# A change to a kernel

A Trainium2 kernel in raw Bass. Each change is traced through the code before it is run; then its result is given, and at the end why.

## The inputs

From the reference program:

~~~python
kernel_name = 'mk_hybrid_d1_jaxref_r8_4b864a'
~~~

The reference program's inputs, by name, type and shape:

~~~text
L0_attn_a_hidden_states: float32 [32, 256, 128]
L0_attn_a_Wq: float32 [128, 128]
L0_attn_a_bq: float32 [128]
L0_attn_a_Wk: float32 [128, 128]
L0_attn_a_bk: float32 [128]
L0_attn_a_Wv: float32 [128, 128]
L0_attn_a_bv: float32 [128]
L0_attn_a_rel_bias: float32 [32, 16]
L0_attn_b_qkv_proj: float32 [384, 128]
L0_attn_b_qkv_bias: float32 [384]
L0_attn_b_out_proj: float32 [128, 128]
L0_attn_b_out_bias: float32 [128]
L0_ffn_sg: float32 [352, 128]
L0_ffn_su: float32 [352, 128]
L0_ffn_sd: float32 [128, 352]
L0_ffn_rg: float32 [7, 352, 128]
L0_ffn_ru: float32 [7, 352, 128]
L0_ffn_rd: float32 [7, 128, 352]
L0_ffn_wr: float32 [7, 128]
L0_ffn_rb: float32 [7]
~~~

## The kernel

This version passes the check below. Parts that the changes do not touch are left out, as marked.

~~~python
import numpy as np
import concourse.bass as bass
from concourse import mybir
F32 = mybir.dt.float32
F32R = mybir.dt.float32r
BF16 = mybir.dt.bfloat16
I32 = mybir.dt.int32
U32 = mybir.dt.uint32
ALU = mybir.AluOpType
ACT = mybir.ActivationFunctionType
AX = mybir.AxisListType
P = 128
BATCH, SEQ, D = 32, 256, 128
HEADS, DH = 16, 8
BUCKETS = 32
ROUTED, INNER = 7, 352
CHUNK = 512
TOK = CHUNK // P
TOKENS = BATCH * SEQ
PASSES = TOKENS // CHUNK
GROUPS = HEADS // 4
UNITS = 2 * HEADS
EPS = 1e-5
MAGIC = float(0x5F3759DF)
# ... lines 25 to 31 stand in the diff
Z_RING, PT_RING, NM_RING = 4, 8, 8
DVE_COPIES = (3, 11, 19, 27)
BLOCK = CHUNK
# ... lines 35 to 41 stand in the diff
HIGH_Q, HIGH_K = (0, 1), (0, 2)
C_ID, C_IOTA = 0, P
C_RANK = C_IOTA + 8
C_IDS = C_RANK + 8
C_TAIL = C_IDS + 2 * 2 * TOK
C_HEAD = C_TAIL + TOK
C_KEPT = C_BEFORE = C_HEAD + 4
C_HOT = C_BEFORE + P
# ... lines 50 to 56 stand in the diff
    c[:, C_ID:C_ID + P] = np.eye(P)
    c[:, C_IOTA:C_IOTA + 8] = np.arange(8)
    c[:, C_RANK:C_RANK + 8] = REGION * np.arange(8)
# ... lines 60 to 79 left out
def block_constants():
    c = np.zeros((1, B_ALL), np.float32)
    e = np.arange(8)
    c[0, B_STEP:B_STEP + 16] = BLOCK * np.arange(16)
    c[0, B_UPTO:B_UPTO + 64] = (e[None, :] <= e[:, None]).reshape(-1)
# ... lines 85 to 90 stand in the diff
        self.kind, self.i = kind, i
        self.g = i if kind == "A" else i + PASSES
        self.first = isinstance(i, int) and i == 0
    def count(self, per, n):
        per = per if isinstance(per, dict) else {"A": per, "B": per}
        before = 0 if self.kind == "A" else PASSES * per["A"]
        return self.i * per[self.kind] + (CREDIT + before + n)
    def before(self, per, n=0):
        return self.count(per, -n)
class Block:
# ... lines 101 to 107 stand in the diff
        self.last = isinstance(i, int) and self.number == BLOCKS - 1
    def next(self):
        return Block(self.kind, self.i, self.k + 1)
    def previous(self):
# ... lines 112 to 120 stand in the diff
    "spread": {"sync": 4.0}, "vcopy": {"pool": 0.5},
    "keep": {"pool": 0.7}, "scores": {"pe": 0.45, "dve": 1.0, "act": 1.0}, "probs": {"pe": 0.6, "act": 0.6, "dve": 0.7},
    "mix": {"pe": 1.0, "dve": 0.45}, "context": {"pe": 0.3, "dve": 0.6, "pool": 0.4},
    "bscores": {"pe": 1.0, "dve": 1.4, "act": 0.65}, "bprobs": {"dve": 0.72}, "bmix": {"pe": 1.7, "dve": 0.6},
    "bturn": {"pe": 0.6, "act": 0.6}, "bout": {"pe": 1.25, "dve": 0.7},
    "begin": {"pool": 0.7}, "stats2": {"dve": 1.8}, "newton2": {"pool": 4.0}, "xn2": {"dve": 1.5}, "rows": {"pool": 1.2},
# ... lines 127 to 132 left out
FLOW = ("pe", "act", "dve", "pool", "sync")
# ... lines 134 to 261 left out
    last = UNITS + (LEAD["A"] if lead else 0)
# ... lines 263 to 287 left out
    return eng in WORK[step]
def order(kind, experts, units, head):
    left = {e: [] for e in FLOW}
    needs, tail = {}, {}
# ... lines 292 to 308 left out
    done, free, out = {}, {e: 0.0 for e in FLOW}, {e: [] for e in FLOW}
# ... lines 310 to 333 left out
def run_passes(engine, name, kind, experts, units, head, before=lambda: None, after=lambda: None):
    def run(steps, this, following, ahead):
        before()
        for group, step, n in steps[name]:
            if group == 0:
                experts(this, step, n)
            elif group == 2:
                head(ahead, step, n)
            elif step in ("scores", "probs") and n >= UNITS:
                units(ahead, step, n - UNITS)
            else:
                units(following, step, n)
        after()
# ... lines 347 to 352 left out
def spread(ap, axis, n):
    ap = ap.unsqueeze(axis)
    shape = list(ap.shape)
    shape[axis] = n
    return ap.broadcast_to(shape)
def program(nc, x, w_qk, b_qk, w_vvo, b_rows, rel, w_shared, w_routed, wd, wr, const, bconst, out):
    def sb(name, shape, dt=F32):
        return nc.alloc_sbuf_tensor(name, shape, dt)
    cst = sb("cst", [P, C_KEPT])
    ident = cst[:, C_ID:C_ID + P]
    bcst = sb("bcst", [1, B_ALL])
    before = sb("before", [P, P], BF16)
# ... lines 365 to 399 left out
    h1F = sb("h1F", [P, TOK, D])
    xo = sb("xo", [P, TOK, D])
    xs = sb("xs", [P, 2, TOK, ROW])
# ... lines 403 to 423 left out
    index = sb("index", [P, 2, TOK], I32)
# ... lines 425 to 428 left out
    needed = sb("needed", [1, 8])
    upto = sb("upto", [1, 8, 8])
    ends = sb("ends", [1, 8])
# ... lines 432 to 448 stand in the diff
    flip = probT[:, 1, 0:P]
    before_raw = probT[:, 1, P:2 * P]
    ws_raw = probT[:, 2:4, 0:INNER]
    BANKS = ("S0", "S1", "T0", "T1", "O", "E0", "E1", "Y")
    bank = {n: nc.alloc_psum_tensor(f"bank_{n}", [P, 512], F32) for n in BANKS}
# ... lines 454 to 457 left out
    x2 = nc.dram_tensor("x2", [TOKENS + BLOCK, D], F32).ap()
    regions = nc.dram_tensor("regions", [ROUTED * REGION + BLOCK, ROW], F32).ap()
    w_parts = nc.dram_tensor("w_parts", [2 * ROUTED, P, 2 * INNER], F32).ap()
    sem = nc.alloc_semaphore
    setup_landed, weights_landed = sem("setup_landed"), sem("weights_landed")
    trev_stored, bias_landed = sem("trev_stored"), sem("bias_landed")
    flipped, bias_ready = sem("flipped"), sem("bias_ready")
    setup_dve, setup_pe, setup_pool, spare_rows = sem("setup_dve"), sem("setup_pe"), sem("setup_pool"), sem("spare_rows")
    ws_landed, ws_cut = sem("ws_landed"), sem("ws_cut")
    raw_landed, part_ready, part_stored = sem("raw_landed"), sem("part_ready"), sem("part_stored")
    x_landed, moments1, rstd1, normed1 = sem("x_landed"), sem("moments1"), sem("rstd1"), sem("normed1")
    turned1, xnT_ready, qk_done, qk_high, qk_out = sem("turned1"), sem("xnT_ready"), sem("qk_done"), sem("qk_high"), sem("qk_out")
    v_done, v_out, v_copied = sem("v_done"), sem("v_out"), sem("v_copied")
    spread_landed = [sem(f"spread_landed_{g}") for g in range(GROUPS)]
    kept, scored, biased, exp_done = sem("kept"), sem("scored"), sem("biased"), sem("exp_done")
    transposed, copied_act, copied_dve = sem("transposed"), sem("copied_act"), sem("copied_dve")
    mixed, oT_ready, context_turned, context_out, h1_part = (
        sem("mixed"), sem("oT_ready"), sem("context_turned"), sem("context_out"), sem("h1_part"))
    b_scored, b_biased, b_exp, b_turned = sem("b_scored"), sem("b_biased"), sem("b_exp"), sem("b_turned")
    b_mixed, b_context, ctx_turned, ctxT_ready, b_outed, h1_done = (
        sem("b_mixed"), sem("b_context"), sem("ctx_turned"), sem("ctxT_ready"), sem("b_outed"), sem("h1_done"))
    h1F_ready, moments2, rstd2, normed2 = sem("h1F_ready"), sem("moments2"), sem("rstd2"), sem("normed2")
    rows_ready, turned2, xf_ready, xh_ready, xl_ready = (
        sem("rows_ready"), sem("turned2"), sem("xf_ready"), sem("xh_ready"), sem("xl_ready"))
    logits_done, lg_ready, gap_ready, e2_ready = sem("logits_done"), sem("lg_ready"), sem("gap_ready"), sem("e2_ready")
    marked, ranked, placed, indexed, tallied, scattered = (
        sem("marked"), sem("ranked"), sem("placed"), sem("indexed"), sem("tallied"), sem("scattered"))
    gate_done, th_ready, a_ready, up_done, h_ready = (
        sem("gate_done"), sem("th_ready"), sem("a_ready"), sem("up_done"), sem("h_ready"))
    down_done, summed, ended, xo_ready, stored = sem("down_done"), sem("summed"), sem("ended"), sem("xo_ready"), sem("stored")
# ... lines 488 to 498 stand in the diff
    CONTEXTS = A_ONLY(2 * GROUPS)
    BY_ACT = A_ONLY(UNITS - len(DVE_COPIES))
    BY_DVE = A_ONLY(len(DVE_COPIES))
    passed = {}
    def alone(eng):
        if eng not in passed:
            passed[eng] = sem(f"passed_{len(passed)}")
        eng.sem_inc(passed[eng], 1)
    def landed(p):
        return (p.i + 1) * 16 if p.kind == "A" else (p.i + 1) * 64 + 16 * PASSES
    def scattered_before(p):
        return CLEARED + p.g * (16 * 2 * TOK)
# ... lines 511 to 514 left out
    def wait_copy(eng, p, n):
        back = [m for m in range(UNITS) if copier(m) == copier(n)]
        upto = sum(m <= n for m in back) if n >= 0 else sum(m <= n + UNITS for m in back) - len(back)
# ... lines 518 to 521 left out
    def copy_probs(eng, copy, done, p, n):
        eng.wait_ge(transposed, p.count(A_ONLY(UNITS), n + 1))
        eng.wait_ge(mixed, p.count(CONTEXTS, (n - PT_RING) // 4 + 1))
        copy(probT[:, n % PT_RING, :], bank[f"T{n % 2}"][:, :]).then_inc(done, 1)
# ... lines 526 to 534 stand in the diff
    with nc.Block() as block:
        @block.sync
        def _(sp):
            sp.sem_inc(stored, 16)
# ... lines 539 to 546 left out
            sp.dma_start(bcst[:, :], bconst).then_inc(setup_landed, 16)
            def load(p):
                sp.wait_ge(normed1, p.before(1))
                sp.wait_ge(kept, p.before(1))
                if p.kind == "A":
                    src = x[bass.ds(p.i * CHUNK, CHUNK), :].rearrange("(t p) d -> p t d", p=P)
# ... lines 553 to 559 stand in the diff
                if step == "load" and not (p.kind == "A" and p.first):
                    load(p)
                elif step == "spread":
# ... lines 563 to 566 left out
                    for c in range(4):
                        for m, (dst, high) in enumerate(((qx, HIGH_Q), (kx, HIGH_K))):
                            src = (qk_hi if c in high else qk_lo)[32 * n:32 * n + 32, m, :]
                            sp.dma_start(dst[c:P:4, n, :].bitcast(F32), src.bitcast(F32)).then_inc(spread_landed[n], 16)
            def experts(p, step, n):
                if step == "raw":
                    sp.wait_ge(part_ready, p.count(A_ONLY(2), 0))
                    sp.dma_start(raw[:, :], w_routed[bass.ds(p.i, 1), :, :].rearrange("a p c -> (a p) c")
                                 ).then_inc(raw_landed, 16)
                elif step == "lay":
                    sp.wait_ge(part_ready, p.count(A_ONLY(2), 2))
                    sp.dma_start(w_parts[bass.ds(p.i, 1), :, :].rearrange("a p c -> (a p) c"),
# ... lines 579 to 586 left out
            sp.dma_start(bc[:, 0:width], bass.AP(b_rows.tensor, b_rows.offset, [[0, P], [1, width]])
                         ).then_inc(weights_landed, 16)
            sp.dma_start(router[:, 0:7], wr).then_inc(weights_landed, 16)
            sp.dma_start(wds[:, :, :], wd[ROUTED]).then_inc(weights_landed, 16)
# ... lines 591 to 594 left out
            skewed = bass.AP(trev_dram.tensor, trev_dram.offset, [[1, P], [512, HEADS], [1, 3 * P]])
            sp.dma_start(bias_a, skewed).then_inc(bias_landed, 16)
            for kind in "AB":
                run_passes(sp, "sync", kind, experts, units, head)
                layer = "AB".index(kind)
                sp.wait_ge(table_ready, layer + 1)
                sp.wait_ge(scattered, CLEARED + (layer + 1) * PASSES * 16 * 2 * TOK)
                sp.wait_ge(part_stored, 16 + 16 * 2 * ROUTED)
                for e in range(ROUTED):
                    at_row = sp.value_load(tails[0:1, e:e + 1], min_val=0, max_val=ROUTED * REGION - BLOCK)
# ... lines 605 to 627 stand in the diff
            for s in (kept, rstd1, rstd2, v_copied, h1_part, h1F_ready, rows_ready, xh_ready, xl_ready, part_ready):
                pool.sem_inc(s, CREDIT)
            steps = [0]
# ... lines 631 to 635 left out
            def then(instruction):
                mark_step(instruction)
                settle()
# ... lines 639 to 642 left out
            def rstd(k, done):
                v, yy, a, b = (rs[:, k, m, :] for m in range(4))
                then(pool.tensor_scalar(v, moments[:, k, :, 1], EPS, None, ALU.add))
                then(pool.tensor_scalar(yy.bitcast(I32), v.bitcast(I32), -0.5, MAGIC, ALU.mult, ALU.add))
                for m in range(NEWTON):
                    then(pool.tensor_tensor(a, yy, yy, ALU.mult))
                    then(pool.tensor_tensor(b, a, v, ALU.mult))
                    then(pool.tensor_scalar(a, b, -0.5, 1.5, ALU.mult, ALU.add))
                    last = pool.tensor_tensor(yy, yy, a, ALU.mult)
                    if m < NEWTON - 1:
                        then(last)
                last.then_inc(done, 1)
            def head(p, step, n):
                if step == "newton1":
                    pool.wait_ge(moments1, p.count(1, 1))
                    pool.wait_ge(normed1, p.before(1))
                    alone(pool)
# ... lines 660 to 675 left out
            def units(p, step, n):
                if step == "keep":
                    pool.wait_ge(x_landed, landed(p))
# ... lines 679 to 685 left out
                elif step == "context":
# ... lines 687 to 691 left out
                    pool.tensor_tensor(dst, dst, ctxt[:, n % 2, :, :], ALU.add).then_inc(h1_part, 1)
            def experts(p, step, n):
# ... lines 694 to 706 left out
                elif step == "rows":
# ... lines 708 to 712 left out
                    pool.tensor_scalar(ids[:, :, :], ids[:, :, :], float(CHUNK if p.kind == "A" else 4 * TOK), None, ALU.add
                                       ).then_inc(rows_ready, 1)
                elif step == "cut2":
                    if n == 0:
                        pool.wait_ge(xf_ready, p.count(1, 1))
                        pool.wait_ge(up_done, p.before(NT))
                        alone(pool)
                        pool.tensor_copy(xh[:, :], xf[:, :]).then_inc(xh_ready, 1)
                    else:
                        pool.wait_ge(xh_ready, p.count(1, 1))
                        alone(pool)
                        pool.tensor_tensor(xl[:, :], xf[:, :], xh[:, :].bitcast(F32), ALU.subtract).then_inc(xl_ready, 1)
                elif step == "scatter":
                    k, t = n // TOK, n % TOK
                    if n == 0:
# ... lines 728 to 730 left out
                        alone(pool)
                    pool.indirect_dma_start(
                        out=regions[:, :], out_offset=bass.IndirectOffsetOnAxis(ap=index[:, k, t:t + 1], axis=0),
                        in_=xs[:, k, t, :], in_offset=None).then_inc(scattered, 16)
                elif step == "part":
                    if n == 0:
                        pool.wait_ge(raw_landed, p.i * 16 + 16)
                        pool.wait_ge(part_stored, p.i * 16 + 16)
                        alone(pool)
                        pool.tensor_copy(part[:, 0, :], raw[:, :]).then_inc(part_ready, 1)
                    else:
                        pool.wait_ge(part_ready, p.count(A_ONLY(2), 1))
                        alone(pool)
                        pool.tensor_tensor(part[:, 1, :], raw[:, :], part[:, 0, :].bitcast(F32), ALU.subtract
# ... lines 745 to 774 stand in the diff
            pool.tensor_tensor(ws[:, :, 1, :], ws_raw, ws[:, :, 0, :].bitcast(F32), ALU.subtract).then_inc(ws_cut, 1)
            pool.wait_ge(weights_landed, 6 * 16)
            for kind in "AB":
                layer = "AB".index(kind)
# ... lines 779 to 784 stand in the diff
        def _(act):
            for s in (exp_done, copied_act, xnT_ready, qk_high, b_exp, ctxT_ready, xf_ready, e2_ready, th_ready, summed,
                      xbh_ready, b_th, y_ready):
                act.sem_inc(s, CREDIT)
            def head(p, step, n):
                half = "AB".index(p.kind)
                if step == "turn1":
                    act.wait_ge(turned1, p.count(1, 1))
                    act.wait_ge(v_done, p.before(1))
                    act.activation(xnT[:, :], bank["E0"][:, :], ACT.Copy).then_inc(xnT_ready, 1)
                elif step == "qk" and p.kind == "A":
# ... lines 796 to 799 left out
                    act.activation(qk_hi[:, n, :], bank[("E1", "E0")[n]][:, :], ACT.Identity, bias=bcol[:, half, n:n + 1]
                                   ).then_inc(qk_high, 1)
                elif step == "qk":
                    act.wait_ge(qk_done, p.count(2, n + 1))
                    act.wait_ge(b_scored, p.before(B_ONLY(GROUPS)))
                    if n == 0:
                        act.activation(qb[:, :], bank["E1"][:, :], ACT.Identity, bias=bcol[:, half, 0:1]).then_inc(qk_out, 1)
                    else:
                        for h in range(4):
                            src = bank["E0"][:, :].rearrange("p (t j m) -> p t j m", t=TOK, j=4)
# ... lines 810 to 828 left out
            def experts(p, step, n):
# ... lines 830 to 837 left out
                elif step == "gate":
                    lo, hi = TILES[n]
                    act.wait_ge(gate_done, p.count(NT, n + 1))
                    act.wait_ge(h_ready, p.count(NT, n - 1))
                    act.activation(th[0:hi - lo, n % 2, :], bank["E0"][0:hi - lo, :], ACT.Tanh, scale=0.5).then_inc(th_ready, 1)
# ... lines 843 to 854 left out
            def gate_of(b, n):
                lo, hi = TILES[n]
# ... lines 857 to 859 left out
                act.activation(th[0:hi - lo, k % 2, :], pair(k)[0][0:hi - lo, :], ACT.Tanh, scale=0.5).then_inc(b_th, 1)
            def high_of(b):
                act.wait_ge(x_turned, b.count(1, 1))
                act.wait_ge(b_up, b.count(NT, -NT))
                act.activation(xbh[b.k % 2][:, :], bank["E0"][:, :], ACT.Copy).then_inc(xbh_ready, 1)
            def sum_of(b):
                act.wait_ge(b_down, b.count(NT, NT))
                act.wait_ge(y_turned, b.count(1, 0))
                act.activation(y[:, :], bank["Y"][:, :], ACT.Copy).then_inc(y_ready, 1)
# ... lines 869 to 890 left out
        def _(dve):
# ... lines 892 to 898 left out
            dve.memset(tail[:, :, :], 0.0).then_inc(setup_dve, 1)
# ... lines 900 to 904 left out
            for half in range(2):
                dve.tensor_scalar(bcol[:, half, 0:1], bcol[:, half, 0:1], SCALE, None, ALU.mult).then_inc(setup_dve, 1)
                dve.tensor_scalar(proj[:, half, 0, :], proj[:, half, 0, :], SCALE, None, ALU.mult).then_inc(setup_dve, 1)
            dve.tensor_scalar(kcol[:, :], cst[:, C_HEAD:C_HEAD + 4], bcol[:, 1, 1:2], None, ALU.mult).then_inc(setup_dve, 1)
# ... lines 909 to 915 left out
            def then(instruction):
                mark_step(instruction)
                settle()
# ... lines 919 to 922 left out
            def moments_of(source, k, done):
# ... lines 924 to 928 left out
                last.then_inc(done, 1)
            def normalise(source, dst, k, done):
# ... lines 931 to 933 left out
                last.then_inc(done, 1)
            def head(p, step, n):
                if step == "stats1":
                    dve.wait_ge(x_landed, landed(p))
# ... lines 938 to 943 left out
                elif step == "qk":
# ... lines 945 to 950 left out
                    dve.scalar_tensor_tensor(out=qk_lo[:, n, :], in0=bank[("E1", "E0")[n]][:, :], scalar=bcol[:, half, n:n + 1],
                                             in1=qk_hi[:, n, :].bitcast(F32), op0=ALU.add, op1=ALU.subtract).then_inc(qk_out, 1)
                elif step == "v":
# ... lines 954 to 956 left out
                    dve.tensor_tensor(vnew[:, :, :], bank["E1"][:, :].rearrange("p (t d) -> p t d", t=TOK),
                                      spread(bc[:, m * P:(m + 1) * P], 1, TOK), ALU.add).then_inc(v_out, 1)
            def units(p, step, n):
# ... lines 960 to 977 left out
                elif step == "context":
# ... lines 979 to 982 left out
                    dve.tensor_tensor(ctxt[:, n % 2, :, :].rearrange("p t (j d) -> p (t j) d", d=DH), o[:, :, 0:DH],
                                      spread(rec[:, 0:8], 2, DH), ALU.mult).then_inc(context_out, 1)
                elif step == "bscores":
# ... lines 986 to 989 left out
                    dve.tensor_tensor(z[:, n, :].rearrange("p (h m) -> p h m", m=32), sc,
                                      spread(maxb[:, n, :], 2, 32), ALU.subtract).then_inc(b_biased, 1)
# ... lines 992 to 995 left out
                elif step == "bmix":
# ... lines 997 to 1000 left out
                    dve.tensor_tensor(ctxb[:, n, :].rearrange("p (h d) -> p h d", d=DH), o[:, :, 0:DH],
                                      spread(rec[:, :], 2, DH), ALU.mult).then_inc(b_context, 1)
                elif step == "bout":
# ... lines 1004 to 1006 left out
                    dve.tensor_tensor(h1[:, :, :], h1[:, :, :], o, ALU.add).then_inc(h1_done, 1)
            def route(p, n):
# ... lines 1009 to 1025 left out
                else:
                    dve.wait_ge(ranked, p.before(1))
                    dve.tensor_tensor(mark[:, :, :], hot2[:, 0, :, :], hot2[:, 1, :, :], ALU.add).then_inc(marked, 1)
            def experts(p, step, n):
# ... lines 1030 to 1045 left out
                elif step == "share":
# ... lines 1047 to 1056 left out
                    else:
# ... lines 1058 to 1060 left out
                        dve.tensor_scalar(xs[:, :, :, D], share[:, 1:3, :], 0.5, None, ALU.mult).then_inc(weighed, 1)
                elif step == "rank":
                    if n == 0:
                        dve.wait_ge(ranked, p.count(1, 1))
                        dve.tensor_tensor(place[:, :, :], bank["Y"][:, 0:8 * TOK].rearrange("p (t e) -> p t e", t=TOK),
                                          spread(cst[:, C_RANK:C_RANK + 8], 1, TOK), ALU.add).then_inc(placed, 1)
# ... lines 1067 to 1079 left out
                    else:
                        settle()
                        dve.tensor_tensor(so_far[:, :], so_far[:, :], in_pass[:, :], ALU.add).then_inc(tallied, 1)
                elif step == "gate":
                    lo, hi = TILES[n]
                    dve.wait_ge(th_ready, p.count(NT, n + 1))
                    a = th[0:hi - lo, n % 2, :]
                    dve.scalar_tensor_tensor(out=a, in0=a, scalar=1.0, in1=bank["E0"][0:hi - lo, :], op0=ALU.add,
                                             op1=ALU.mult).then_inc(a_ready, 1)
                elif step == "up":
                    lo, hi = TILES[n]
# ... lines 1091 to 1093 left out
                    dve.tensor_tensor(hid[0:hi - lo, n, :], th[0:hi - lo, n % 2, :], bank["E1"][0:hi - lo, :], ALU.mult
                                      ).then_inc(h_ready, 1)
                elif step == "end":
# ... lines 1097 to 1099 left out
                    dve.tensor_tensor(xo[:, :, :], bank["Y"][:, :].rearrange("p (t d) -> p t d", t=TOK), h1F[:, :, :], ALU.add
                                      ).then_inc(xo_ready, 1)
            def make_table(layer):
                dve.wait_ge(counted, layer + 1)
                count_afresh()
                then(dve.tensor_copy(found[:, :], bank["Y"][0:1, 0:8]))
                then(dve.tensor_tensor(steps16[:, :, :], spread(found[:, :], 2, 16), spread(bcst[:, B_STEP:B_STEP + 16], 1, 8),
                                       ALU.is_gt))
                then(dve.tensor_reduce(needed[:, :], steps16[:, :, :], AX.X, ALU.add))
                then(dve.tensor_tensor(upto[:, :, :], spread(needed[:, :], 1, 8),
                                       bcst[:, B_UPTO:B_UPTO + 64].rearrange("p (a b) -> p a b", a=8), ALU.mult))
                then(dve.tensor_reduce(ends[:, :], upto[:, :, :], AX.X, ALU.add))
                then(dve.tensor_tensor(past[:, :, :], spread(bcst[:, B_NUMBER:B_NUMBER + BLOCKS], 2, ROUTED),
# ... lines 1113 to 1125 stand in the diff
                dve.tensor_tensor(tails[:, :], found[:, :], bcst[:, B_BASE:B_BASE + 8], ALU.add).then_inc(table_ready, 1)
            def low_of(b):
                dve.wait_ge(xbh_ready, b.count(1, 1))
                dve.wait_ge(b_up, b.count(NT, -NT))
                dve.tensor_tensor(xbl[b.k % 2][:, :], bank["E0"][:, :], xbh[b.k % 2][:, :].bitcast(F32), ALU.subtract
                                  ).then_inc(xbl_ready, 1)
            def tile_of(b, n):
                lo, hi = TILES[n]
                k = NT * b.k + n
                gate, up = pair(k)
                a = th[0:hi - lo, k % 2, :]
                dve.wait_ge(b_th, b.count(NT, n + 1))
                dve.scalar_tensor_tensor(out=a, in0=a, scalar=1.0, in1=gate[0:hi - lo, :], op0=ALU.add, op1=ALU.mult
                                         ).then_inc(b_a, 1)
                dve.wait_ge(b_a, b.count(NT, n + 1))
                dve.wait_ge(b_up, b.count(NT, n + 1))
                dve.wait_ge(b_down, b.count(NT, n + 1 - NT))
# ... lines 1143 to 1151 stand in the diff
                tile_of(b, 0)
                if not b.last:
                    low_of(b.next())
                tile_of(b, 1)
                if not b.opens:
# ... lines 1157 to 1165 left out
        def _(pe):
            for s in (turned1, qk_done, v_done, scored, transposed, mixed, context_turned, b_scored, b_mixed, ctx_turned,
                      b_outed, turned2, logits_done, ranked, gate_done, up_done, down_done, ended, x_turned, b_gate, b_up,
                      b_down, y_turned):
# ... lines 1170 to 1173 left out
            pe.wait_ge(setup_pool, 2)
# ... lines 1175 to 1182 left out
            def turn(name, source, done):
                for t in range(TOK):
                    last = pe.transpose(bank[name][:, t * P:(t + 1) * P], source[:, t, 0:D], ident)
                last.then_inc(done, 1)
# ... lines 1187 to 1210 left out
            def units(p, step, n):
                if step == "scores":
# ... lines 1213 to 1218 left out
                    for t in range(2):
                        lo = b * SEQ + t * P
# ... lines 1221 to 1290 left out
            def experts(p, step, n):
# ... lines 1292 to 1302 left out
                elif step == "rank":
# ... lines 1304 to 1306 left out
                    last = pe.matmul(bank["Y"][:, 0:8 * TOK], ones[:, :], spread(so_far[:, :], 1, TOK), start=False, stop=False)
                    for t in range(TOK - 1):
                        last = pe.matmul(bank["Y"][:, 8 * (t + 1):8 * TOK], ones[:, :], spread(mark[:, t, :], 1, TOK - 1 - t),
                                         start=False, stop=(t == TOK - 2))
                    last.then_inc(ranked, 1)
                elif step == "gate":
                    lo, hi = TILES[n]
# ... lines 1314 to 1318 left out
                    product(bank["E0"][0:hi - lo, :], ws[:, 0, :, :], lo, hi, xh[:, :], xl[:, :]).then_inc(gate_done, 1)
                elif step == "up":
                    lo, hi = TILES[n]
# ... lines 1322 to 1326 left out
                    product(bank["E1"][0:hi - lo, :], ws[:, 1, :, :], lo, hi, xh[:, :], xl[:, :]).then_inc(up_done, 1)
                elif step == "down":
                    pe.wait_ge(h_ready, p.count(NT, NT))
                    pe.wait_ge(placed, p.count(1, 1))
                    for m, (lo, hi) in enumerate(TILES):
                        last = pe.matmul(bank["Y"][:, :], wds[0:hi - lo, m, :], hid[0:hi - lo, m, :], start=(m == 0),
                                         stop=(m == NT - 1))
                    last.then_inc(down_done, 1)
                elif step == "end":
                    pe.wait_ge(summed, p.count(1, 1))
                    for t in range(TOK):
# ... lines 1338 to 1351 stand in the diff
                x_hi, x_lo = xbh[b.k % 2][:, :], xbl[b.k % 2][:, :]
                product(gate[0:hi - lo, :], w[:, 0, :, :], lo, hi, x_hi, x_lo).then_inc(b_gate, 1)
                pe.wait_ge(b_h, b.count(NT, n - 1))
                product(up[0:hi - lo, :], w[:, 1, :, :], lo, hi, x_hi, x_lo).then_inc(b_up, 1)
            def down(b, n):
                lo, hi = TILES[n]
                pe.wait_ge(b_h, b.count(NT, n + 1))
                if n == 0:
                    pe.wait_ge(y_ready, b.count(1, 0))
                pe.matmul(bank["Y"][:, :], wdb[b.k % RING][0:hi - lo, n, :], hid[0:hi - lo, n, :], start=(n == 0),
                          stop=(n == NT - 1)).then_inc(b_down, 1)
            def turn_out(b):
                pe.wait_ge(y_ready, b.count(1, 1))
                pe.wait_ge(y_out, b.count(1, 0))
                for t in range(TOK):
                    last = pe.transpose(bank["E1"][:, t * P:(t + 1) * P], y[:, t * P:(t + 1) * P], ident)
                last.then_inc(y_turned, 1)
            def block_of(b):
                if b.opens:
                    turn_in(b)
                gate_and_up(b, 0)
                if not b.last:
                    turn_in(b.next())
                if not b.opens:
                    down(b.previous(), 2)
                gate_and_up(b, 1)
                if not b.opens:
# ... lines 1379 to 1385 left out
            for kind in "AB":
                layer = "AB".index(kind)
                run_passes(pe, "pe", kind, experts, units, head)
                pe.wait_ge(tallied, CREDIT + PASSES * (layer + 1))
                pe.wait_ge(xo_ready, CREDIT + PASSES * (layer + 1))
# ... lines 1391 to 1421 left out
~~~

## The check

Each version is built for the chip and then run in the instruction-level simulator with its race detector on. The run must end, and the outputs must be finite and agree with the reference within bounds. A version can fail by a data race, a semaphore race, a deadlock, NaN or inf, wrong values, a read of memory that it has not written, or a refusal by the build. The simulator fills memory that was never written with NaN and refuses most reads of bytes that still belong to an earlier tile. The race detector takes semaphore waits and drains, with what follows from them, as order. Queue order serves between TensorE's matmuls and transposes, except in the row-tile case below; on another engine it does not order a compute instruction's write after an earlier compute instruction's read, whatever the distance. It also counts as data races, when nothing orders them, two engines on one PSUM bank and 32-partition quadrant, reads included; two matmuls from different row tiles of one tiling mode into one bank and quadrant; and two Pool instructions in which different Q7 cores both read or both write the same 16 partitions, the cores being counted from each operand's start partition. A wait on an engine's compute instruction covers its earlier compute instructions. Most reads of SBUF or PSUM bytes last written under another tensor's name are refused, padding included.

## Change 1, to the kernel above

~~~diff
--- before.py
+++ after.py
@@ -25,7 +25,7 @@
 NEWTON = 3
 FAR = 3.0e38
 CREDIT = 8
-ADDED, CLEARED = 128, 64
+ADDED, CLEARED = 32, 64
 TILES = ((0, P), (P, 2 * P), (2 * P, INNER))
 NT = len(TILES)
 LEAD = {"A": 4, "B": 0}
@@ -35,7 +35,7 @@
 REGION = TOKENS + BLOCK
 BLOCKS = 2 * TOKENS // BLOCK + ROUTED - 1
 ROW = D + 2
-ROUND, RING = 6, 3
+ROUND, RING, ROW_RING, Y_RING = 6, 3, 6, 3
 VW = DH + 1
 SLOTS = 7
 SCALE = float(DH) ** -0.5
@@ -50,7 +50,8 @@
 C_FLIP = C_HOT + 512
 C_ALL = C_FLIP + P
 B_STEP, B_UPTO, B_NUMBER, B_ROWS, B_BASE = 0, 16, 80, 80 + BLOCKS, 80 + 2 * BLOCKS
-B_ALL = B_BASE + 8
+B_PAST = B_BASE + 8
+B_ALL = B_PAST + 4 * BLOCKS
 def constants():
     c = np.zeros((P, C_ALL), np.float32)
     p = np.arange(P)
@@ -85,6 +86,12 @@
     c[0, B_NUMBER:B_NUMBER + BLOCKS] = np.arange(BLOCKS)
     c[0, B_ROWS:B_ROWS + BLOCKS] = BLOCK * np.arange(BLOCKS)
     c[0, B_BASE:B_BASE + 8] = REGION * e
+    for layer in range(2):
+        for back in range(1, 3):
+            for b in range(BLOCKS):
+                r = (b - back) % Y_RING
+                rounds = layer * len(range(r, BLOCKS, Y_RING)) + len(range(r, max(b - back + 1, 0), Y_RING))
+                c[0, B_PAST + (2 * layer + back - 1) * BLOCKS + b] = ADDED + 64 * rounds
     return c
 class Pass:
     def __init__(self, kind, i):
@@ -101,7 +108,6 @@
     def __init__(self, kind, i, k):
         self.layer, self.k = "AB".index(kind), k
         self.number = i * ROUND + k
-        self.turn = i * (ROUND // RING) + k // RING
         self.g = self.number + BLOCKS * self.layer
         self.kind, self.i = kind, i
         self.opens = isinstance(i, int) and self.number == 0
@@ -112,9 +118,10 @@
         return Block(self.kind, self.i, self.k - 1)
     def count(self, per, n):
         return self.g * per + (CREDIT + n)
-    def landed(self, n):
-        full = len(range(self.k % RING, BLOCKS, RING)) * self.layer
-        return self.turn * (16 * n) + 16 * n * (full + 1)
+    def landed(self, ring, n):
+        full = len(range(self.k % ring, BLOCKS, ring)) * self.layer
+        turn = self.i * (ROUND // ring) + self.k // ring
+        return turn * (16 * n) + 16 * n * (full + 1)
 WORK = {
     "load": {"sync": 3.0}, "stats1": {"dve": 1.8}, "newton1": {"pool": 4.0}, "xn1": {"dve": 1.5},
     "turn1": {"pe": 0.6, "act": 0.6}, "qk": {"pe": 0.95, "act": 0.7, "dve": 0.7}, "v": {"pe": 1.25, "dve": 0.7},
@@ -432,17 +439,18 @@
     past = sb("past", [1, BLOCKS, ROUTED])
     gone = sb("gone", [1, BLOCKS, ROUTED])
     expert = sb("expert", [1, 2, BLOCKS])
+    gone_by = sb("gone_by", [1, BLOCKS])
     begins = sb("begins", [1, 2, BLOCKS])
-    table = sb("table", [1, 2, BLOCKS], I32)
+    table = sb("table", [1, 4, BLOCKS], I32)
     tails = sb("tails", [1, 8], I32)
     tail = sb("tail", [P, TOK, ROW])
-    rows = [sb(f"rows{k}", [P, TOK, ROW]) for k in range(3)]
+    rows = [sb(f"rows{k}", [P, TOK, ROW]) for k in range(ROW_RING)]
     wb = [sb(f"wb{k}", [P, 2, 2, INNER], F32R) for k in range(3)]
     wdb = [sb(f"wdb{k}", [P, NT, P]) for k in range(3)]
     xbh = [sb(f"xbh{k}", [P, CHUNK], F32R) for k in range(2)]
     xbl = [sb(f"xbl{k}", [P, CHUNK], F32R) for k in range(2)]
     y = sb("y", [P, CHUNK])
-    yrows = [sb(f"yrows{k}", [P, TOK, D]) for k in range(2)]
+    yrows = [sb(f"yrows{k}", [P, TOK, D]) for k in range(Y_RING)]
     trev = z[0:HEADS, 2, :]
     relb = z[0:BUCKETS, 3, 0:HEADS]
     hot = probT[0:BUCKETS, 0, 0:512]
@@ -488,11 +496,12 @@
     weighed = sem("weighed")
     vstep, pstep = sem("vstep"), sem("pstep")
     counted, table_ready, tail_landed = sem("counted"), sem("table_ready"), sem("tail_landed")
-    row_landed = [sem(f"row_landed_{k}") for k in range(3)]
+    row_landed = [sem(f"row_landed_{k}") for k in range(ROW_RING)]
     w_landed = [sem(f"w_landed_{k}") for k in range(3)]
     x_turned, xbh_ready, xbl_ready = sem("x_turned"), sem("xbh_ready"), sem("xbl_ready")
     b_gate, b_th, b_a, b_up, b_h, b_down = sem("b_gate"), sem("b_th"), sem("b_a"), sem("b_up"), sem("b_h"), sem("b_down")
-    y_ready, y_turned, y_out, added = sem("y_ready"), sem("y_turned"), sem("y_out"), sem("added")
+    y_ready, y_turned, y_out = sem("y_ready"), sem("y_turned"), sem("y_out")
+    added = [sem(f"added_{k}") for k in range(Y_RING)]
     A_ONLY = lambda n: {"A": n, "B": 0}
     B_ONLY = lambda n: {"A": 0, "B": n}
     V_COPIES = {"A": GROUPS, "B": 1}
@@ -526,9 +535,16 @@
     def positions(dram, i, j):
         v = dram[0:TOKENS, :].rearrange("(l c t j) d -> j l c t d", l=BATCH, c=PASSES, t=TOK)[j]
         return v[:, bass.ds(i, 1), :, :].rearrange("l a t d -> l (a t) d")
+    def wait_added(eng, b, back):
+        if not (isinstance(b.g, int) and b.g < back * Y_RING):
+            eng.wait_ge(added[b.k % Y_RING], b.landed(Y_RING, 4) + (ADDED - 64 * back))
+    def all_added(eng, layers):
+        for r in range(Y_RING):
+            eng.wait_ge(added[r], ADDED + 64 * layers * len(range(r, BLOCKS, Y_RING)))
     def blocks(engine, kind, run):
-        run(Block(kind, 0, 0))
-        with engine.Fori(0, (BLOCKS - 2) // ROUND) as i:
+        for k in range(1 + ROUND):
+            run(Block(kind, 0, k))
+        with engine.Fori(1, (BLOCKS - 2) // ROUND) as i:
             for k in range(1, 1 + ROUND):
                 run(Block(kind, i, k))
         run(Block(kind, (BLOCKS - 2) // ROUND, 1))
@@ -553,7 +569,7 @@
                     sp.dma_start(xin[:, :, :], src).then_inc(x_landed, 16)
                     return
                 if p.first:
-                    sp.wait_ge(added, ADDED + 64 * BLOCKS)
+                    all_added(sp, 1)
                 for j in range(4):
                     sp.dma_start(xin[32 * j:32 * j + 32, :, :], positions(x2, p.i, j)).then_inc(x_landed, 16)
             def head(p, step, n):
@@ -605,23 +621,33 @@
                     sp.dma_start(regions[bass.ds(at_row, BLOCK), :].rearrange("(p t) d -> p t d", t=TOK), tail[:, :, :]
                                  ).then_inc(tail_landed, 16)
                 sp.wait_ge(tail_landed, 16 * ROUTED * (layer + 1))
-                def fetch(b):
-                    r = b.k % 3
-                    sp.wait_ge(x_turned, b.count(1, -2))
-                    sp.wait_ge(y_out, b.count(1, -2))
-                    if not (b.opens and b.layer == 0):
-                        sp.wait_ge(added, b.g * 64 + (ADDED - 128))
-                    e = sp.value_load(table[0:1, 0, bass.ds(b.number, 1)], min_val=0, max_val=ROUTED - 1)
+                def fetch_rows(b):
+                    r = b.k % ROW_RING
+                    wait_added(sp, b, ROW_RING // Y_RING)
+                    alone(sp)
+                    sp.wait_ge(x_turned, b.count(1, 1 - ROW_RING))
+                    sp.wait_ge(y_out, b.count(1, 1 - ROW_RING))
+                    alone(sp)
                     row = sp.value_load(table[0:1, 1, bass.ds(b.number, 1)], min_val=0, max_val=ROUTED * REGION)
                     sp.dma_start(rows[r][:, :, :], regions[bass.ds(row, BLOCK), :].rearrange("(p t) d -> p t d", t=TOK)
                                  ).then_inc(row_landed[r], 16)
+                def fetch_weights(b):
+                    r = b.k % RING
                     sp.wait_ge(b_down, b.count(NT, -2 * NT))
+                    alone(sp)
+                    e = sp.value_load(table[0:1, 0, bass.ds(b.number, 1)], min_val=0, max_val=ROUTED - 1)
                     sp.dma_start(wb[r][:, :, :, :].rearrange("p u s c -> p u (s c)").bitcast(F32),
                                  w_parts[bass.ds(e * 2, 2), :, :].rearrange("u p c -> p u c")).then_inc(w_landed[r], 16)
                     sp.dma_start(wdb[r][:, :, :].rearrange("p n h -> p (n h)"),
                                  wd[bass.ds(e, 1), :, :, :].rearrange("a p n h -> (a p) (n h)")).then_inc(w_landed[r], 16)
+                def fetch(b):
+                    if b.opens:
+                        fetch_rows(b)
+                    if not b.last:
+                        fetch_rows(b.next())
+                    fetch_weights(b)
                 blocks(sp, kind, fetch)
-            sp.wait_ge(added, ADDED + 64 * 2 * BLOCKS)
+            all_added(sp, 2)
             sp.wait_ge(stored, 16 * (1 + PASSES + 4 * PASSES))
         @block.gpsimd
         def _(pool):
@@ -745,30 +771,34 @@
                                            ).then_inc(part_ready, 1)
             def add(b):
                 pool.wait_ge(y_out, b.count(1, 1))
-                pool.wait_ge(added, b.g * 64 + ADDED)
                 alone(pool)
+                for back in range(1, 3):
+                    past_it = pool.value_load(table[0:1, 1 + back, bass.ds(b.number, 1)], min_val=ADDED,
+                                              max_val=ADDED + 64 * 2 * BLOCKS)
+                    pool.wait_ge(added[(b.k - back) % Y_RING], past_it)
+                    alone(pool)
                 dram = x2 if b.layer == 0 else out
                 for t in range(TOK):
                     pool.indirect_dma_start(
-                        out=dram, out_offset=bass.IndirectOffsetOnAxis(ap=rows[b.k % RING][:, t, D + 1:D + 2].bitcast(I32), axis=0),
-                        in_=yrows[b.k % 2][:, t, :], in_offset=None, compute_op=ALU.add).then_inc(added, 16)
+                        out=dram, out_offset=bass.IndirectOffsetOnAxis(ap=rows[b.k % ROW_RING][:, t, D + 1:D + 2].bitcast(I32), axis=0),
+                        in_=yrows[b.k % Y_RING][:, t, :], in_offset=None, compute_op=ALU.add).then_inc(added[b.k % Y_RING], 16)
             pool.wait_ge(setup_landed, 6 * 16)
             pool.wait_ge(setup_dve, 6)
             pool.tensor_copy(tail[:, :, D + 1:D + 2].bitcast(I32), cst[:, C_TAIL:C_TAIL + TOK].unsqueeze(2)).then_inc(setup_pool, 1)
             pool.memset(ones[:, :], 1.0).then_inc(setup_pool, 1)
             pool.wait_ge(setup_pool, 2)
             pool.tensor_scalar(index[:, 0, :], tail[:, :, D + 1].bitcast(I32), float(ROUTED * REGION - TOKENS), None, ALU.add
-                               ).then_inc(spare_rows, 1)
-            pool.wait_ge(spare_rows, 1)
+                               ).then_inc(setup_pool, 1)
+            pool.wait_ge(setup_pool, 3)
             for t in range(TOK):
                 pool.indirect_dma_start(
                     out=regions[:, :], out_offset=bass.IndirectOffsetOnAxis(ap=index[:, 0, t:t + 1], axis=0),
                     in_=tail[:, t, :], in_offset=None).then_inc(scattered, 16)
-            for dram in (x2, out):
-                for t in range(TOK):
-                    pool.indirect_dma_start(
-                        out=dram, out_offset=bass.IndirectOffsetOnAxis(ap=tail[:, t, D + 1:D + 2].bitcast(I32), axis=0),
-                        in_=tail[:, t, 0:D], in_offset=None).then_inc(added, 16)
+            for n, done in enumerate(added + added + [spare_rows, spare_rows]):
+                t = n % TOK
+                pool.indirect_dma_start(
+                    out=(x2, out)[n // TOK], out_offset=bass.IndirectOffsetOnAxis(ap=tail[:, t, D + 1:D + 2].bitcast(I32), axis=0),
+                    in_=tail[:, t, 0:D], in_offset=None).then_inc(done, 16)
             pool.wait_ge(ws_landed, 16)
             pool.tensor_copy(ws[:, :, 0, :], ws_raw).then_inc(ws_cut, 1)
             pool.wait_ge(ws_cut, 1)
@@ -779,6 +809,9 @@
                 first_id = C_IDS + layer * 2 * TOK
                 pool.tensor_copy(ids[:, :, :], cst[:, first_id:first_id + 2 * TOK].rearrange("p (k t) -> p k t", k=2))
                 run_passes(pool, "pool", kind, experts, units, head, count_afresh, settle)
+                pool.wait_ge(spare_rows, 32)
+                for r in range(Y_RING):
+                    pool.wait_ge(added[r], ADDED)
                 pool.wait_ge(stored, 16 * (1 + PASSES) if kind == "A" else 16 * (1 + PASSES + 4 * PASSES))
                 blocks(pool, kind, add)
         @block.scalar
@@ -1113,13 +1146,21 @@
                                        spread(ends[:, 0:ROUTED], 1, BLOCKS), ALU.is_ge))
                 then(dve.tensor_tensor(gone[:, :, :], past[:, :, :], spread(needed[:, 0:ROUTED], 1, BLOCKS), ALU.mult))
                 then(dve.tensor_reduce(expert[:, 0, :], past[:, :, :], AX.X, ALU.add))
-                then(dve.tensor_reduce(begins[:, 0, :], gone[:, :, :], AX.X, ALU.add))
-                then(dve.scalar_tensor_tensor(out=begins[:, 1, :], in0=begins[:, 0, :], scalar=-float(BLOCK),
+                then(dve.tensor_reduce(gone_by[:, :], gone[:, :, :], AX.X, ALU.add))
+                then(dve.scalar_tensor_tensor(out=begins[:, 1, :], in0=gone_by[:, :], scalar=-float(BLOCK),
                                               in1=bcst[:, B_ROWS:B_ROWS + BLOCKS], op0=ALU.mult, op1=ALU.add))
                 then(dve.scalar_tensor_tensor(out=begins[:, 0, :], in0=expert[:, 0, :], scalar=float(REGION),
                                               in1=begins[:, 1, :], op0=ALU.mult, op1=ALU.add))
                 then(dve.tensor_scalar(expert[:, 1, :], expert[:, 0, :], float(ROUTED - 1), None, ALU.min))
                 then(dve.tensor_scalar(begins[:, 1, :], begins[:, 0, :], float(ROUTED * REGION), None, ALU.min))
+                for back in range(1, 3):
+                    lo = B_PAST + (2 * layer + back - 1) * BLOCKS
+                    number = bcst[:, B_NUMBER:B_NUMBER + BLOCKS]
+                    then(dve.scalar_tensor_tensor(out=begins[:, 0, :], in0=gone_by[:, :], scalar=float(back - 1), in1=number,
+                                                  op0=ALU.add, op1=ALU.is_lt))
+                    then(dve.scalar_tensor_tensor(out=begins[:, 0, :], in0=begins[:, 0, :], scalar=-64.0,
+                                                  in1=bcst[:, lo:lo + BLOCKS], op0=ALU.mult, op1=ALU.add))
+                    then(dve.tensor_copy(table[:, 1 + back, :], begins[:, 0, :]))
                 then(dve.tensor_copy(table[:, 0, :], expert[:, 1, :]))
                 then(dve.tensor_copy(table[:, 1, :], begins[:, 1, :]))
                 then(dve.memset(so_far[:, :], 0.0))
@@ -1143,9 +1184,9 @@
                 dve.tensor_tensor(hid[0:hi - lo, n, :], a, up[0:hi - lo, :], ALU.mult).then_inc(b_h, 1)
             def rows_of(b):
                 dve.wait_ge(y_turned, b.count(1, 1))
-                dve.wait_ge(added, b.g * 64 + (ADDED - 64))
-                dve.tensor_tensor(yrows[b.k % 2][:, :, :], bank["E1"][:, :].rearrange("p (t d) -> p t d", t=TOK),
-                                  spread(rows[b.k % RING][:, :, D], 2, D), ALU.mult).then_inc(y_out, 1)
+                wait_added(dve, b, 1)
+                dve.tensor_tensor(yrows[b.k % Y_RING][:, :, :], bank["E1"][:, :].rearrange("p (t d) -> p t d", t=TOK),
+                                  spread(rows[b.k % ROW_RING][:, :, D], 2, D), ALU.mult).then_inc(y_out, 1)
             def block_of(b):
                 if b.opens:
                     low_of(b)
@@ -1338,14 +1379,14 @@
                         last = pe.transpose(bank["Y"][:, t * P:(t + 1) * P], total[:, t * P:(t + 1) * P], ident)
                     last.then_inc(ended, 1)
             def turn_in(b):
-                pe.wait_ge(row_landed[b.k % RING], b.landed(1))
+                pe.wait_ge(row_landed[b.k % ROW_RING], b.landed(ROW_RING, 1))
                 pe.wait_ge(xbl_ready, b.count(1, 0))
-                turn("E0", rows[b.k % RING], x_turned)
+                turn("E0", rows[b.k % ROW_RING], x_turned)
             def gate_and_up(b, n):
                 lo, hi = TILES[n]
                 gate, up = pair(NT * b.k + n)
                 if n == 0:
-                    pe.wait_ge(w_landed[b.k % RING], b.landed(2))
+                    pe.wait_ge(w_landed[b.k % RING], b.landed(RING, 2))
                     pe.wait_ge(xbl_ready, b.count(1, 1))
                 pe.wait_ge(b_a, b.count(NT, n - 1))
                 w = wb[b.k % RING]
~~~

### Trace

1. The hunks, in order.
 - `ADDED` goes from 128 to 32. `ROW_RING = 6` and `Y_RING = 3` are new.
 - `bcst` gains `B_PAST`, 4*38 floats.
 - `Block.turn` is removed and `landed` takes a ring.
 - `gone_by` is new, `table` has 4 rows, `rows` has 6 buffers and `yrows` has 3.
 - `row_landed` has 6 semaphores, and `added` becomes 3 semaphores.
 - `wait_added` and `all_added` are new, and `blocks` unrolls 0..6.
 - `fetch` splits into rows (one block ahead) and weights.
 - `add` waits on values loaded from `table`.
 - The spare-row setup shares its increments over `added` and `spare_rows`.
 - Pool waits for the setup before its blocks.
 - `make_table` writes `table` rows 2 and 3.
 - `rows_of`, `turn_in` and `gate_and_up` are re-indexed.

2. Block walk. `BLOCKS` = 2*8192/512+7-1 = 38, and (38-2)//6 = 6. Static blocks are 0..6, the loop i=1..5 with k=1..6 gives 7..36, and the last is i=6, k=1, number 37. Each block occurs once. `number` = 6i+k, so `b.k % 3` and `b.k % 6` are true ring indices, and `Block(5,7)` is 37 with turn 6, the same as `Block(6,1)`.

3. Setup counts. `added + added + [spare_rows, spare_rows]` has 8 entries, so `n // TOK` is 0 four times and 1 four times. Each `added[r]` gets 32 = `ADDED`, and `spare_rows` gets 32. Pool waits for both before `blocks`. The third `setup_pool` increment follows a wait on 2, so PE's `wait_ge(setup_pool, 2)` still has one meaning.

4. Is `yrows` reused too early? For b=3, `landed(3,4)` is 64+64 and `wait_added(dve,b,1)` adds 32-64, giving 96 = 32+64, which is block 0 complete. Blocks 0..2 skip the wait. In layer 1, block 0 needs 32+64*13, and ring 0 has blocks 0,3,...,36, thirteen of them. Rings 1 and 2 have 13 and 12. At most one block per ring is in flight, so every waited value is a complete multiple and no later increment can substitute for an earlier one.

5. Is `rows` overwritten early? Block 7 takes `rows[1]`. `wait_added(sp,b,2)` gives 64*(7//3)+64+(32-128) = 96, which is block 1 on ring 1 complete, including the DMA that reads its offsets. `x_turned` and `y_out` at `count(1,-5)` cover block 1 as well. At the layer change `rows[0]` was last used by block 36, beyond those counts. There `all_added(sp, 1)` before the first B load covers it.

6. Can the early fetch deadlock? `fetch(b)` first fetches rows of b+1, needing block b-5 added. `y_out` of b-5 needs rows and weights of blocks around b-4, fetched earlier. `fetch_weights(b)` needs the downs of b-3. Neither wait points forward. Left-out PE and DVE lines delay `turn_out` by about a block, which leaves several blocks of slack.

7. Table operands. `gone_by` is written by `tensor_reduce` before its reads. `begins[:, 0, :]` is reused only after the `min` has read it, each instruction being wrapped in `then`. The in-place `scalar_tensor_tensor` runs on one partition with every operand starting at 0. Pool loads `table` after `y_out`, which follows SP's wait on `table_ready` through rows and PE. Layer 1 rewrites `table` only after `all_added(sp, 1)` has let B loads start.

8. Values in `table` rows 2 and 3. The constant for block b and back is "block b-back complete". DVE subtracts 64 where `gone_by + back - 1 < number`, that is where b-back is not before the first block of b's expert. For b=0, back 1: ring 2, no rounds, 0<0 is false, value 32. For b=1, back 1: 32+64, 0<1 is true, value 32, so block 0 of the same expert is not awaited. Across an expert change the full value remains. The premise is that blocks of one expert name different destination rows. For real experts this holds if routing picks two different experts per token. An expert's tail lies only in its last block.

9. Does the premise hold for blocks after the last expert? For them `past` is 1 for all seven experts, so `expert` is 7 and `gone_by` is the total needed, T. Their start is `min(begins, ROUTED * REGION)`, so each reads the same 512 spare rows of `regions`. Setup filled those from `tail`, whose ids are `C_TAIL`. Two such blocks therefore name the same 512 destination rows of `x2` or `out`.

10. How many are there? T is the sum of seven ceilings over 16384 assignments, from 32 to 38. With ordinary counts the padding is about 3.5 blocks, so T is mostly 35 or 36. T ≤ 36 leaves at least two spare blocks. With T=36, blocks 36 and 37 are spare. The exact T depends on the drawn inputs.

11. What orders add(37) after add(36)? For 37, back 1: ring 0, constant 32+64*13. 36+0<37 is true, so 32+64*12, which is block 33. Back 2: ring 2, 36+1<37 is false, so block 35 complete. DVE's `wait_added` on ring 1 covers block 34. SP's fetch of 37's rows covers block 31. `y_out(37)` follows `y_out(36)`, not the DMAs of 36. Pool's issue order is not completion order: the Trainium skill says of DMA that two DMAs through one engine are not ordered, and that an accumulate beside another access of the same bytes needs the earlier one's semaphore. So no path exists. The removed `pool.wait_ge(added, b.g * 64 + ADDED)` was the line that ordered them.

12. Correction to weight: the data there are zeros (`tail` is memset, its column D is 0), and these rows lie past `TOKENS`, so results do not change. What remains is two read-modify-writes of the same DRAM rows. The four DMAs of one block also run unordered on one tensor, with different rows, so the fault shows if the detector resolves indirect rows. The printed text does not settle that.

13. Space. `rows` adds 3*2080, `yrows` 2048, and the small tables 1064: 9352 bytes per partition. The total cannot be formed, since many allocations are left out. Semaphores grow by 6, counting one for SP's `alone`.

14. Weighing. Ring counts, reuse and deadlock close by steps 3 to 7. The open fault is the spare blocks, seen as one expert by `is_lt` though they share every destination row. It needs T ≤ 36 in either layer, which is likely, and a detector that follows indirect rows. Forecast: a data race in DRAM between accumulates of two consecutive spare blocks, with a pass the main alternative.

Verdict before the run: it fails with a data race (chance of passing: 43 in 100).

### Result

The version failed with a data race.

~~~text
RaceCondition: Single-core race (core 0)
READ(x2) without proper synchronization with prior op WRITE(x2) that updates added_2 to 752, but this READ only waited on added_2 >= 736. Both are SDMA packets (numbered per (queue, engine) ring, over the whole run, in the order their producers registered them): prior is packet #280 on SWDGE queue 0 (qPoolDynamic) engine 0; current is packet #284 on SWDGE queue 0 (qPoolDynamic) engine 0: same ring (engine 0), but no packet from #280 up to (not including) #284 carries DMB, and a bit on the later packet itself orders nothing before it. Remedy: DMB on the earlier packet (or one between them) if t [cut]
Prior Instruction I-3058 :  PL DMACopy out=[dt.float32@x2_set:[[128, 8704], [1, 128]]] in=[dt.float32@yrows2_set:[[512, 128], [1, 128]], dt.int32@rows5_set+129:[[520, 128], [1, 1]], R[Pool_last_index_3056]] queue=qPoolDynamic mode=Copy oob_is_err=True cce_op=AluOpType.add single_packet=False ant_dge_precooked=False  update:S[added_2]+=16
Current Instruction I-3108 :  PL DMACopy out=[dt.float32@x2_set:[[128, 8704], [1, 128]]] in=[dt.float32@yrows0_set:[[512, 128], [1, 128]], dt.int32@rows0_set+129:[[520, 128], [1, 1]], R[Pool_last_index_3106]] queue=qPoolDynamic mode=Copy oob_is_err=True cce_op=AluOpType.add single_packet=False ant_dge_precooked=False  update:S[added_0]+=16
~~~

## Trying a fix

Steps 9 to 11 found this: spare blocks share every destination row. The prior op is block 35 (`yrows2`, `rows5`), whose first DMA takes `added_2` to 752. The current op is block 36 (`yrows0`, `rows0`). Its wait was 800-64 = 736, which covers only block 32.

~~~diff
--- before.py
+++ after.py
@@ -1154,4 +1154,6 @@
                 then(dve.tensor_scalar(expert[:, 1, :], expert[:, 0, :], float(ROUTED - 1), None, ALU.min))
                 then(dve.tensor_scalar(begins[:, 1, :], begins[:, 0, :], float(ROUTED * REGION), None, ALU.min))
+                then(dve.tensor_scalar(begins[:, 0, :], expert[:, 0, :], float(ROUTED), float(BLOCKS), ALU.is_ge, ALU.mult))
+                then(dve.tensor_tensor(gone_by[:, :], gone_by[:, :], begins[:, 0, :], ALU.add))
                 for back in range(1, 3):
                     lo = B_PAST + (2 * layer + back - 1) * BLOCKS
~~~

Where `expert` is 7, `gone_by` grows by 38 after its use in `begins`, so both `is_lt` tests give 0. Block 36 then waits for 800 on `added_2`, and block 37 for block 36. Real experts keep their shorter waits. No memory is added. The risks are two more `then` steps, whose counting lines are left out, and a fault in layer B or at the end that the first error hid. A pass is likely. Chance of passing: 80 in 100.

The patched version passed the check.

The pass confirms that full waits between spare blocks close the race reported in the `x2` layer, and no fault showed in the second layer. It was not run on a chip. It cures the fault and gives up only the overlap of consecutive spare blocks' adds. The same test could instead mask each `is_lt` result. One correction: "covers only block 32" is too narrow, since 736 covers every ring-2 block up to 32.

## Why change 1 failed

The deciding rule is the Trainium skill's, on DMA: an accumulate must wait for the semaphore of an earlier DMA on the same bytes, since sharing a ring does not make the earlier write land before the later read. The starting kernel's `pool.wait_ge(added, b.g * 64 + ADDED)` supplied that wait.

On a chip the race is real, but both blocks add zeros from `tail` to zeroed spare rows, so values should survive; not run, and the lines that set `C_TAIL`'s ids are left out.

The trace in hindsight. The forecast before the run was right about the fault. Steps 9 to 11 decided it and hold. Step 11 worked the pair 37 and 36; the reported pair is one block earlier, by the same arithmetic. If that is the first pair of spare blocks, the experts of the `x2` layer needed 35 blocks, within step 10's condition.

Step 12's doubt about the detector is settled: it does catch accumulates into spare rows. Step 6 rested partly on left-out PE and DVE lines, step 10's "mostly 35 or 36" was an estimate, and step 13's total stayed unformed. The patched version keeps the ring counts of steps 4 and 5 and ran to the end, and no second fault showed.

To carry over. When a wait on all earlier accumulating DMAs is relaxed for blocks thought to write different rows, check the padding blocks past the last real group: they may fall into one group while naming the same rows.
